# A change to a kernel

A Trainium2 kernel in raw Bass. Each change is traced through the code before it is run; then its result is given, and at the end why.

## The inputs

From the reference program:

~~~python
kernel_name = 'mk_flamingo_gated_d2_seqx_r8_f527b0'
~~~

The reference program's inputs, by name, type and shape:

~~~text
x: float32 [8, 256, 128]
ctx_1024: float32 [8, 256, 128]
itok_BxS_0_255: int32 [8, 256]
g_xattn: float32 [2]
g_ffn: float32 [2]
L0_xattn_igate_kernel: float32 [384, 8]
L0_xattn_igate_bias: float32 [8]
L0_xattn_fgate_kernel: float32 [384, 8]
L0_xattn_fgate_bias: float32 [8]
L0_ffn_q_w: float32 [1024, 128]
L0_ffn_k_w: float32 [1024, 128]
L0_ffn_v_w: float32 [64, 128, 128]
L0_ffn_o_w: float32 [64, 128, 128]
L0_ffn_sel_v_w: float32 [64, 128]
L0_ffn_sel_o_w: float32 [64, 128]
L0_ffn_route_scale: float32 [1]
L1_xattn_Wqkv: float32 [4, 384, 128]
L1_xattn_bqkv: float32 [4, 384]
L1_xattn_Wo: float32 [4, 128, 128]
L1_xattn_bo: float32 [4, 128]
L1_xattn_Wq_c: float32 [4, 128, 128]
L1_xattn_Wkv_c: float32 [4, 256, 128]
L1_xattn_Wo_c: float32 [4, 128, 128]
L1_xattn_Wg: float32 [4, 512, 128]
L1_xattn_Wu: float32 [4, 512, 128]
L1_xattn_Wd: float32 [4, 128, 512]
L1_xattn_n1: float32 [4, 128]
L1_xattn_n2: float32 [4, 128]
L1_xattn_n3: float32 [4, 128]
L1_xattn_nf: float32 [128]
L1_ffn_ln_g: float32 [128]
L1_ffn_ln_b: float32 [128]
L1_ffn_Wr: float32 [128, 7]
L1_ffn_W1: float32 [7, 128, 512]
L1_ffn_W3: float32 [7, 128, 512]
L1_ffn_W2: float32 [7, 512, 128]
L1_ffn_W1s: float32 [128, 512]
L1_ffn_W3s: float32 [128, 512]
L1_ffn_W2s: float32 [512, 128]
~~~

## The kernel

This version passes the check below. Parts that the changes do not touch are left out, as marked.

~~~python
import concourse.bass as bass
from concourse import mybir
from contextlib import ExitStack
FP32 = mybir.dt.float32
BF16 = mybir.dt.bfloat16
R32 = mybir.dt.float32r
HIGH, LOW = 0, 1
HALVES = ((HIGH, HIGH), (HIGH, LOW), (LOW, HIGH), (LOW, LOW))
ALU = mybir.AluOpType
ACT = mybir.ActivationFunctionType
AX = mybir.AxisListType
P = 128
B, S, D = 8, 256, 128
TB = S // P
NT = B * TB
NTOK = B * S
# ... lines 17 to 19 left out
class Memory:
    def __init__(self, nc, stack):
        self.nc, self.stack = nc, stack
    def sb(self, name, shape, dtype=FP32):
        return self.stack.enter_context(self.nc.sbuf_tensor(name, shape, dtype))
    def bank(self, name, dtype=FP32, cols=512):
        return self.stack.enter_context(self.nc.psum_tensor(name, [P, cols], dtype))
    def sem(self, name):
        return self.stack.enter_context(self.nc.semaphore(name))
def load_inputs(nc, k, io):
    with ExitStack() as stack:
# ... lines 31 to 34 left out
        x_in, ctx_in, g_in = m.sem("x_in"), m.sem("ctx_in"), m.sem("g_in")
        const_made, transposed = m.sem("const_made"), m.sem("ctx_transposed")
# ... lines 37 to 69 left out
        def _(act):
            act.wait_ge(g_in, 32)
            nc.scalar.activation(k.gate[:], graw[:], ACT.Tanh)
            for c in range(4):
                act.wait_ge(transposed, 4 * c + 4)
                nc.scalar.activation(k.ctxT[:, 512 * c:512 * c + 512], banks[c][:], ACT.Copy)
# ... lines 76 to 123 left out
def mlstm(nc, k, io):
    NH, HD = 8, 16
    with ExitStack() as stack:
        m = Memory(nc, stack)
        XnT = m.sb("m_XnT", [P, NTOK])
        with ExitStack() as inner:
            layer_norm(nc, k, k.X, Memory(nc, inner).sb("m_Xn", [P, NT, D]), XnT, tag="m_")
        aT, enT = m.sb("aT", [P, NT, NH]), m.sb("enT", [P, NT, NH])
        neg_max2, sel2 = m.sb("neg_max2", [NH, 2, NTOK], R32), m.sb("sel2", [NH, NH, P], R32)
        with ExitStack() as inner:
            n = Memory(nc, inner)
            neg_max, sel = n.sb("neg_max", [NH, NTOK]), n.sb("sel", [NH, NH, P])
            mlstm_gates(nc, k, io, XnT, neg_max, aT, enT, sel)
            split_halves(nc, [(neg_max, neg_max2)], [(sel, sel2)], "m")
        HO = m.sb("HO", [P, NT, NH, HD + 1])
        mlstm_heads(nc, k, io, XnT, neg_max2, aT, sel2, HO)
        mlstm_finish(nc, k, enT, HO)
def mlstm_gates(nc, k, io, XnT, neg_max, aT, enT, sel):
    NH = 8
    with ExitStack() as stack:
# ... lines 144 to 146 left out
        IG, F, T, CS, A, M = (m.sb("g_" + n, [NH, NTOK]) for n in ("IG", "F", "T", "CS", "A", "M"))
        banks = [m.bank(f"gate_bank{i}") for i in range(8)]
        w_in, projected, pre_ready, abs_ready, log_ready = (m.sem("mg_" + n) for n in ("w_in", "projected", "pre_ready", "abs_ready", "log_ready"))
        a_ready, sum_ready, en_ready, transposed = (m.sem("mg_" + n) for n in ("a_ready", "sum_ready", "en_ready", "transposed"))
        block = stack.enter_context(nc.Block())
        @block.sync
        def _(sp):
            sp.dma_start(wi[:], io["L0_xattn_igate_kernel"].rearrange("(c p) n -> p c n", p=P)).then_inc(w_in, 16)
            sp.dma_start(wf[:], io["L0_xattn_fgate_kernel"].rearrange("(c p) n -> p c n", p=P)).then_inc(w_in, 16)
            sp.dma_start(bi[:], io["L0_xattn_igate_bias"].rearrange("(n a) -> n a", a=1)).then_inc(w_in, 16)
            sp.dma_start(bf[:], io["L0_xattn_fgate_bias"].rearrange("(n a) -> n a", a=1)).then_inc(w_in, 16)
        @block.gpsimd
        def _(pool):
            nc.gpsimd.memset(sel[:], 0.0)
            pool.drain()
            nc.gpsimd.affine_select(out=sel[:], in_=sel[:], compare_op=ALU.not_equal, fill=1.0,
                                    base=0, pattern=[[-1, NH], [0, P]], channel_multiplier=1)
        @block.tensor
        def _(pe):
            pe.wait_ge(w_in, 64)
            for c in range(4):
                for g, w in enumerate((wi, wf)):
                    for part, src in enumerate((XnT, k.ctxT, k.ctxT)):
                        last = nc.tensor.matmul(banks[4 * g + c][0:NH, :], w[:, part, :], src[:, 512 * c:512 * c + 512],
                                                start=part == 0, stop=part == 2)
                    last.then_inc(projected, 1)
            pe.wait_ge(a_ready, 1)
            pe.wait_ge(en_ready, 1)
            for t in range(NT):
                nc.tensor.transpose(banks[0][:, NH * t:NH * t + NH], A[:, P * t:P * t + P], k.ident[0:NH, 0:NH])
                last = nc.tensor.transpose(banks[1][:, NH * t:NH * t + NH], M[:, P * t:P * t + P], k.ident[0:NH, 0:NH])
            last.then_inc(transposed, 1)
        @block.scalar
        def _(act):
            for c in range(4):
                act.wait_ge(projected, 2 * c + 2)
                nc.scalar.activation(IG[:, 512 * c:512 * c + 512], banks[c][0:NH, :], ACT.Identity, bias=bi[:, 0:1])
                nc.scalar.activation(F[:, 512 * c:512 * c + 512], banks[4 + c][0:NH, :], ACT.Identity, bias=bf[:, 0:1]).then_inc(pre_ready, 1)
            act.wait_ge(abs_ready, 1)
            nc.scalar.activation(T[:], T[:], ACT.Exp, scale=-1.0)
            act.drain()
            nc.scalar.activation(T[:], T[:], ACT.Ln, bias=k.ones[0:NH, 0:1]).then_inc(log_ready, 1)
            act.wait_ge(sum_ready, 1)
            nc.scalar.activation(M[:], CS[:], ACT.Exp, scale=-1.0).then_inc(en_ready, 1)
        @block.vector
        def _(dve):
            dve.wait_ge(pre_ready, 4)
            nc.vector.scalar_tensor_tensor(T[:], F[:], -1.0, F[:], ALU.mult, ALU.max).then_inc(abs_ready, 1)
            dve.wait_ge(log_ready, 1)
            nc.vector.scalar_tensor_tensor(F[:], F[:], 0.0, T[:], ALU.min, ALU.subtract)
            dve.drain()
            for b in range(B):
                row = slice(S * b, S * b + S)
                nc.vector.tensor_tensor_scan(CS[:, row], k.ones[0:NH, 0:S], F[:, row], 0.0, ALU.mult, ALU.add)
            dve.drain()
            nc.vector.tensor_tensor(A[:], IG[:], CS[:], ALU.subtract).then_inc(a_ready, 1)
            dve.drain()
            for b in range(B):
                row = slice(S * b, S * b + S)
                nc.vector.tensor_tensor_scan(M[:, row], A[:, row], A[:, row], -3e38, ALU.max, ALU.max)
            dve.drain()
            nc.vector.tensor_scalar(neg_max[:], M[:], -1.0, None, ALU.mult)
            nc.vector.tensor_tensor(CS[:], CS[:], M[:], ALU.add).then_inc(sum_ready, 1)
            dve.wait_ge(transposed, 1)
            nc.vector.tensor_copy(aT[:].rearrange("p t h -> p (t h)"), banks[0][:, 0:NT * NH])
            nc.vector.tensor_copy(enT[:].rearrange("p t h -> p (t h)"), banks[1][:, 0:NT * NH])
def split_halves(nc, pairs, exact, tag):
    with ExitStack() as stack:
        high_ready = Memory(nc, stack).sem(tag + "_high_ready")
        block = stack.enter_context(nc.Block())
        @block.scalar
        def _(act):
            for src, dst in pairs:
                nc.scalar.activation(dst[:, HIGH, :], src[:], ACT.Copy).then_inc(high_ready, 1)
            for src, dst in exact:
                nc.scalar.activation(dst[:], src[:], ACT.Copy)
        @block.vector
        def _(dve):
            for i, (src, dst) in enumerate(pairs):
                dve.wait_ge(high_ready, i + 1)
                nc.vector.tensor_tensor(dst[:, LOW, :], src[:], dst[:, HIGH, :].bitcast(FP32), ALU.subtract)
def mlstm_heads(nc, k, io, XnT, neg_max2, aT, sel2, HO):
    NH, HD = 8, 16
# ... lines 230 to 238 stand in the diff
        ex = [m.bank(f"mh_ex{i}") for i in range(2)]
        ob = m.bank("mh_out")
        split, scored, exponents, decayed, weighted, summed, stored = (
            m.sem("mh_" + n) for n in ("split", "scored", "exponents", "decayed", "weighted", "summed", "stored"))
        block = stack.enter_context(nc.Block())
        @block.sync
        def _(sp):
            sp.dma_start(k.v_w[:], io["L0_ffn_v_w"].rearrange("e d p -> d e p")).then_inc(k.experts_in, 16)
# ... lines 247 to 265 stand in the diff
                        for i, (kh, qh) in enumerate(HALVES):
                            last = nc.tensor.matmul(sc[h % 2][:, at:at + n], k16[:, h, kh, keys:keys + P], q16[:, h, qh, first:first + n],
                                                    start=i == 0, stop=i == len(HALVES) - 1)
                    last.then_inc(scored, 1)
                    for first, at, n in ((0, 0, S), (P, S, P)):
                        for half in (HIGH, LOW):
                            nc.tensor.matmul(ex[h % 2][:, at:at + n], sel2[:, h, :], neg_max2[:, half, bass.ds(b * S + first, n)], start=half == HIGH, stop=False)
                        last = nc.tensor.matmul(ex[h % 2][:, at:at + P], k.identb[:], k.causalb[:, 1, :], start=False, stop=True)
                    last.then_inc(exponents, 1)
                scores(0)
                for h in range(NH):
                    if h + 1 < NH:
                        scores(h + 1)
                    pe.wait_ge(weighted, b * NH + (h + 1))
                    c = CT[:, h % 2, :]
                    v = lambda jt: k.ctx_ones[:, bass.ds(b * TB + jt, 1), h, :].rearrange("p a d -> p (a d)")
                    o = lambda t: ob[:, (t * NH + h) * (HD + 1):(t * NH + h + 1) * (HD + 1)]
                    nc.tensor.matmul(o(0), c[:, 0:P], v(0), start=True, stop=True)
                    nc.tensor.matmul(o(1), c[:, P:S], v(0), start=True, stop=False)
                    nc.tensor.matmul(o(1), c[:, S:W], v(1), start=False, stop=True).then_inc(summed, 1)
                pe.wait_ge(stored, b + 1)
        @block.scalar
        def _(act):
            with act.Fori(0, B) as b:
                nc.scalar.activation(a_now[:], aT[:, bass.ds(b * TB, TB), :], ACT.Copy)
                act.drain()
                for h in range(NH):
                    act.wait_ge(exponents, b * NH + (h + 1))
                    if h >= 2:
                        act.wait_ge(weighted, b * NH + (h - 1))
                    nc.scalar.activation(DT[:, h % 2, 0:S], ex[h % 2][:, 0:S], ACT.Exp, bias=a_now[:, 0, h:h + 1])
                    nc.scalar.activation(DT[:, h % 2, S:W], ex[h % 2][:, S:W], ACT.Exp, bias=a_now[:, 1, h:h + 1]).then_inc(decayed, 1)
                act.wait_ge(summed, b * NH + NH)
                nc.scalar.activation(HO[:, bass.ds(b * TB, TB), :, :].rearrange("p t h d -> p (t h d)"), ob[:, 0:TB * NH * (HD + 1)], ACT.Copy).then_inc(stored, 1)
        @block.vector
        def _(dve):
            with dve.Fori(0, B) as b:
                for h in range(NH):
                    dve.wait_ge(decayed, b * NH + (h + 1))
                    if h >= 2:
                        dve.wait_ge(summed, b * NH + (h - 1))
                    nc.vector.scalar_tensor_tensor(CT[:, h % 2, :], sc[h % 2][:, 0:W], HD ** -0.5, DT[:, h % 2, :],
                                                   ALU.mult, ALU.mult).then_inc(weighted, 1)
def mlstm_finish(nc, k, enT, HO):
    NH, HD = 8, 16
    G = NT * NH
    with ExitStack() as stack:
        m = Memory(nc, stack)
        den, ms, rms = m.sb("den", [P, G]), m.sb("ms", [P, G]), m.sb("rms", [P, G])
        Hn, SQ = m.sb("Hn", [P, G, HD]), m.sb("SQ", [P, G, HD])
        ms_ready, rms_ready = m.sem("ms_ready"), m.sem("rms_ready")
        block = stack.enter_context(nc.Block())
        ho = HO[:].rearrange("p t h d -> p (t h) d")
        @block.vector
        def _(dve):
            nc.vector.scalar_tensor_tensor(den[:], ho[:, :, HD], -1.0, ho[:, :, HD], ALU.mult, ALU.max)
            dve.drain()
            nc.vector.tensor_tensor(den[:], den[:], enT[:].rearrange("p t h -> p (t h)"), ALU.max)
            dve.drain()
            nc.vector.tensor_scalar(den[:], den[:], 1e-6, None, ALU.add)
            dve.drain()
            nc.vector.reciprocal(den[:], den[:])
            dve.drain()
            nc.vector.tensor_tensor(Hn[:], ho[:, :, 0:HD], den[:].unsqueeze(2).broadcast_to([P, G, HD]), ALU.mult)
            dve.drain()
            nc.vector.tensor_tensor(SQ[:], Hn[:], Hn[:], ALU.mult)
            dve.drain()
            nc.vector.tensor_reduce(ms[:], SQ[:], AX.X, ALU.add)
            dve.drain()
            nc.vector.tensor_scalar(ms[:], ms[:], 1.0 / HD, 1e-6, ALU.mult, ALU.add).then_inc(ms_ready, 1)
            dve.wait_ge(rms_ready, 1)
            nc.vector.tensor_tensor(Hn[:], Hn[:], rms[:].unsqueeze(2).broadcast_to([P, G, HD]), ALU.mult)
            dve.drain()
            x = k.X[:].rearrange("p t d -> p (t d)")
            nc.vector.scalar_tensor_tensor(x, Hn[:].rearrange("p g d -> p (g d)"), k.gate[:, 0:1], x, ALU.mult, ALU.add)
        @block.gpsimd
        def _(pool):
            pool.wait_ge(ms_ready, 1)
            nc.gpsimd.tensor_tensor(rms[:], ms[:], k.minus_half[:, 0:G], ALU.pow).then_inc(rms_ready, 1)
def top_two(nc, dve, p, one1, one2, m1, m2, scratch, first, rev, groups, n):
# ... lines 346 to 362 left out
def switch_head(nc, k, io):
    NH, E = 8, 8
    with ExitStack() as stack:
        m = Memory(nc, stack)
        Xn, XnT = m.sb("s_Xn", [P, NT, D]), m.sb("s_XnT", [P, NTOK])
        layer_norm(nc, k, k.X, Xn, XnT, tag="s_")
        G = m.sb("router_gates", [P, NT, 2, NH, E])
        QK = m.sb("QK", [P, NH, P])
        with ExitStack() as inner:
            switch_gates(nc, k, io, Memory(nc, inner), XnT, G, QK)
        switch_attention(nc, k, io, XnT, G, QK, Xn)
# ... lines 374 to 378 left out
def switch_gates(nc, k, io, m, XnT, G, QK):
    NH, E = 8, 8
# ... lines 381 to 389 left out
    w_in, sel_t, sel_c, qk_made, logits, exped = (m.sem("sg_" + n) for n in ("w_in", "sel_t", "sel_c", "qk_made", "logits", "exped"))
# ... lines 391 to 399 left out
    def _(pe):
# ... lines 401 to 403 left out
        for t in range(NT):
            nc.tensor.matmul(banks[t // 4][:, t % 4 * P:t % 4 * P + P], XnT[:, P * t:P * t + P], selT[:],
# ... lines 406 to 441 left out
def switch_attention(nc, k, io, XnT, G, QK, out):
    NH, E = 8, 8
    STEPS = 4 * NH
    with ExitStack() as stack:
# ... lines 446 to 452 left out
        sem = lambda n: m.sem("sa_" + n)
        xb_ready, z_made, z_copied, scored, maxed = (sem(n) for n in ("xb_ready", "z_made", "z_copied", "scored", "maxed"))
        exped, turned, turn_copied, ctx_made, ctx_copied = (sem(n) for n in ("exped", "turned", "turn_copied", "ctx_made", "ctx_copied"))
        pair_made, product_made, halved, product_free, values_ready = (sem(n) for n in ("pair_made", "product_made", "halved", "product_free", "values_ready"))
        block = stack.enter_context(nc.Block())
        @block.tensor
        def _(pe):
            pe.wait_ge(k.experts_in, k.EXPERTS_IN)
            with pe.Fori(0, B) as b:
# ... lines 462 to 464 left out
                def scores(h):
# ... lines 466 to 468 left out
                    last.then_inc(scored, 1)
# ... lines 470 to 503 left out
        def _(act):
            with act.Fori(0, B) as b:
                nc.scalar.activation(xb[:], XnT[:, bass.ds(b * S, S)], ACT.Copy).then_inc(xb_ready, 1)
# ... lines 507 to 527 left out
        def _(dve):
            dve.sem_inc(product_made, 2)
            with dve.Fori(0, B) as b:
                def find_max(h):
                    dve.wait_ge(scored, b * NH + (h + 1))
# ... lines 533 to 542 left out
                def gated_values(h):
                    for t in range(TB):
                        gated(4 * h - 2 + t if h else t, G[:, bass.ds(b * TB + t, 1), 0, h, :].rearrange("p a e -> p (a e)"))
                find_max(0)
                gated_values(0)
                for h in range(NH):
# ... lines 549 to 553 left out
                    for t in range(TB):
                        nc.vector.tensor_scalar(wo[:, t, :], G[:, bass.ds(b * TB + t, 1), 1, h, :].rearrange("p a e -> p (a e)"),
# ... lines 556 to 562 left out
        def _(pool):
            pool.sem_inc(product_free, 2)
            with pool.Fori(0, B) as b:
                for n in range(STEPS):
# ... lines 567 to 576 left out
                    y = out[:, bass.ds(b * TB + t, 1), :].rearrange("p a d -> p (a d)")
# ... lines 578 to 595 left out
class DecoderConstants:
    def __init__(self, m):
        self.cos, self.sin = m.sb("cos", [P, S]), m.sb("sin", [P, S])
        self.rot = m.sb("rot", [P, P])
        self.spread = m.sb("spread", [P, 2, 2, 4, P], R32)
# ... lines 601 to 604 left out
def decoder_constants(nc, k, io, c):
    SCALE = 8 ** -0.5
    with ExitStack() as stack:
# ... lines 608 to 612 left out
        loaded, iota_made = m.sem("dc_loaded"), m.sem("dc_iota_made")
# ... lines 614 to 654 left out
def decoder_layers(nc, k, io, c, XX):
    NH, HD, PAIRS = 16, 8, B // 2
    HG, ROWS = 4, 32
    ONE = 2 * HD
    SCALE = HD ** -0.5
# ... lines 660 to 668 left out
    with ExitStack() as stack:
# ... lines 670 to 676 left out
        qs, ks = rows("qs", [P, 4, S], R32), [rows("ks", [P, 4, S], R32), rows("ks_memory", [P, 4, S], R32)]
        V = rows("V", [P, TB, NH * P], R32)
        OT, o, oT = rows("OT", [P, 4, S]), rows("o", [P, TB, D]), rows("oT", [P, S])
        qk, turned_sin = m.sb("d_qk", [P, 2, S]), m.sb("d_turned_sin", [P, 2, S])
        kc, vc = m.sb("d_kc", [P, 2, S]), m.sb("d_vc", [P, 2, TB * D])
        qc, vf = m.sb("d_qc", [P, S]), m.sb("d_vf", [P, TB * D])
        halves = m.sb("d_halves", [P, 2, 2, S], R32)
# ... lines 684 to 686 left out
        prob, probT = m.sb("d_prob", [P, 2, 512]), m.sb("d_probT", [P, 4, 2, 512], R32)
# ... lines 688 to 691 left out
        sem = lambda n: m.sem("dl_" + n)
        both = lambda n: [sem(n + str(r)) for r in range(2)]
        w_in, w_read, w_turned, w_ready, zeros_set = (sem(n) for n in ("w_in", "w_read", "w_turned", "w_ready", "zeros_set"))
        ss_ready, r_ready, h_ready, h_turned, hT_ready = (both(n) for n in ("ss_ready", "r_ready", "h_ready", "h_turned", "hT_ready"))
        qk_made, qk_biased, qk_turned, roped = (both(n) for n in ("qk_made", "qk_biased", "qk_turned", "roped"))
        mem_ready, memory_made, memory_in, memory_halved = (sem(n) for n in ("mem_ready", "memory_made", "memory_in", "memory_halved"))
# ... lines 698 to 700 left out
        scored, maxed, exped, turned, high_ready, low_ready, attended, O_copied = (
            sem(n) for n in ("scored", "maxed", "exped", "turned", "high_ready", "low_ready", "attended", "O_copied"))
# ... lines 703 to 718 left out
        def _(sp):
            with sp.Fori(0, LAYERS) as l:
                sp.wait_ge(w_read, l + 1)
                def load(at, n, name, cols):
                    w = io["L1_xattn_" + name][bass.ds(l, 1)]
# ... lines 724 to 737 left out
        def _(pe):
# ... lines 739 to 741 left out
            with pe.Fori(0, LAYERS) as l:
# ... lines 743 to 772 left out
                def turn_qk(it, r, banks):
                    pe.wait_ge(qk_biased[r], it + 1)
                    nc.tensor.matmul(banks[1][:], c.rot[:], qk[:].rearrange("p c s -> p (c s)"), start=True, stop=True).then_inc(qk_turned[r], 1)
# ... lines 776 to 789 left out
                def pair(bp, last_pair):
# ... lines 791 to 879 left out
                    def scores(turn, n):
# ... lines 881 to 884 left out
                        for t, keys_n, col in TILES[kind]:
# ... lines 886 to 890 left out
                            else:
                                last = nc.tensor.matmul(A[n % 2][:, col:col + keys_n], k.identb[:],
                                                        c.blocked[:, bass.ds(bp * (2 * TB) + (r * TB + t), 1), :].rearrange("p a s -> p (a s)"),
                                                        start=False, stop=True)
                        last.then_inc(scored, 1)
                    def weighted(turn, n):
# ... lines 897 to 910 left out
                    for turn in range(4):
                        kind = TURNS[turn][1]
                        for n in range(NH):
# ... lines 914 to 922 left out
                            if at >= 2:
                                weighted((at - 2) // NH, (at - 2) % NH)
                            steps_after(turn, n)
                    def last_weighted():
                        for n in (NH - 2, NH - 1):
                            pe.wait_ge(low_ready, it * (4 * NH) + (3 * NH + n + 1))
                            weighted(3, n)
# ... lines 930 to 938 left out
                with pe.Fori(0, PAIRS - 1) as bp:
# ... lines 940 to 942 left out
        def _(act):
            act.sem_inc(O_copied, 1)
            with act.Fori(0, LAYERS) as l:
# ... lines 946 to 948 left out
                nc.scalar.activation(norm_w[:], c.norms[:, :, bass.ds(l, 1)].rearrange("p n a -> p (n a)"), ACT.Copy)
                nc.scalar.activation(bias[:], c.bias_qk[:, bass.ds(l, 1), :].rearrange("p a n -> p (a n)"), ACT.Copy)
# ... lines 951 to 960 left out
                def copy_qk(it, r, bank):
                    act.wait_ge(qk_made[r], it + 1)
                    nc.scalar.activation(qk[:, 0, :], bank[:, 0:S], ACT.Identity, scale=SCALE, bias=bias[:, 0:1])
                    nc.scalar.activation(qk[:, 1, :], bank[:, S:2 * S], ACT.Identity, bias=bias[:, 1:2]).then_inc(qk_biased[r], 1)
# ... lines 965 to 974 left out
                def pair(bp, last_pair):
# ... lines 976 to 1036 left out
                    nc.scalar.activation(mem[:], k.ctxT[:, bass.ds(bp * (2 * S), 2 * S)], ACT.Copy).then_inc(mem_ready, 1)
# ... lines 1038 to 1060 left out
                with act.Fori(0, PAIRS - 1) as bp:
# ... lines 1062 to 1064 left out
        def _(pool):
# ... lines 1066 to 1068 left out
            def split(dst, src, shape):
# ... lines 1070 to 1073 left out
            def split_values(it, r, kind):
# ... lines 1075 to 1080 left out
                for kt in range(TB):
                    nc.gpsimd.tensor_tensor(value_slots(r, kt, 0, HD), by_place(src[:, P * kt:P * kt + P]), one, ALU.mult)
                pool.drain()
                for kt in range(TB):
                    last = nc.gpsimd.tensor_tensor(value_slots(r, kt, HD, HD), by_place(src[:, P * kt:P * kt + P]),
                                                   value_slots(r, kt, 0, HD).bitcast(FP32), ALU.subtract)
                last.then_inc(values_ready[r], 1)
            def first(it, r):
                split_values(it, r, SELF)
                pool.wait_ge(roped[r], it + 1)
                split(lambda half: halves[:, :, half, :], qk[:], [P, 2, S]).then_inc(halved[r], 1)
            def pair(it, last_pair):
# ... lines 1093 to 1095 left out
                split(lambda half: halves[:, :, half, :], kc[:], [P, 2, S]).then_inc(memory_halved, 1)
                for r in range(2):
# ... lines 1098 to 1100 left out
                    split(lambda half: halves[:, QUERIES, half, :], qc[:], [P, S]).then_inc(halved[r], 1)
# ... lines 1102 to 1106 left out
            with pool.Fori(0, LAYERS) as l:
                root(l * PAIRS, 0, 0)
                first(l * PAIRS, 0)
                with pool.Fori(0, PAIRS - 1) as bp:
# ... lines 1111 to 1113 left out
        def _(dve):
# ... lines 1115 to 1121 left out
            with dve.Fori(0, LAYERS) as l:
                def row(bp, r):
                    return XX[:, bass.ds(bp * (2 * TB) + r * TB, TB), :]
# ... lines 1125 to 1138 left out
                def rope(it, r, bank):
# ... lines 1140 to 1142 left out
                    nc.vector.tensor_tensor(qk[:], qk[:], wide(c.cos[:]), ALU.mult)
                    dve.drain()
                    nc.vector.tensor_tensor(qk[:], qk[:], turned_sin[:], ALU.add).then_inc(roped[r], 1)
# ... lines 1146 to 1150 left out
                def pair(bp, last_pair):
                    it = l * PAIRS + bp
                    def normalise(r, a):
                        dve.wait_ge(O_turned[r], it * 2 + (a + 1))
                        wide = [G[t][:].rearrange("p (n w) -> p n w", w=ROWS) for t in range(TB)]
                        of_heads = lambda t, first: wide[t][:, :, first:first + HD].rearrange("p (j q) d -> p j q d", j=4)
# ... lines 1157 to 1160 left out
                        for t in range(TB):
                            nc.vector.tensor_tensor(by_place(proj[:, t]), by_place(proj[:, t]), of_heads(t, HD), ALU.add)
                        dve.drain()
                        for t in range(TB):
                            last = nc.vector.tensor_tensor(by_place(o[r][:, t]), by_place(proj[:, t]),
                                                           rec[:, t].rearrange("p (j q) -> p j q", j=4).unsqueeze(3).broadcast_to([P, 4, 4, HD]), ALU.mult)
                        last.then_inc(o_ready[r], 1)
                    def add_out(r, a):
                        dve.wait_ge(projected[r], it * 2 + (a + 1))
                        y = G[1][:, 0:TB * D].rearrange("p (t d) -> p t d", t=TB)
                        if a == SELF:
                            nc.vector.tensor_tensor(proj[:], y, c.bias_o[:, bass.ds(l, 1), :].broadcast_to([P, TB, D]), ALU.add)
# ... lines 1173 to 1221 left out
                    def find_max(turn, n):
                        kind = TURNS[turn][1]
                        dve.wait_ge(scored, it * (4 * NH) + (turn * NH + n + 1))
# ... lines 1225 to 1253 left out
                nc.vector.tensor_copy(bias_v[:], c.bias_v[:, bass.ds(l, 1), :].rearrange("p a d -> p (a d)"))
# ... lines 1255 to 1258 left out
                with dve.Fori(0, PAIRS - 1) as bp:
                    pair(bp, False)
                pair(PAIRS - 1, True)
def decoder_end(nc, k, c, XX):
    with ExitStack() as stack:
        m = Memory(nc, stack)
        SQ, ss, r = m.sb("e_SQ", [P, NT, D]), m.sb("e_ss", [P, NT]), m.sb("e_r", [P, NT])
        ss_ready, r_ready = m.sem("e_ss_ready"), m.sem("e_r_ready")
# ... lines 1267 to 1284 left out
def moe(nc, k, io):
    with ExitStack() as stack:
        m = Memory(nc, stack)
        hT = m.sb("f_hT", [P, NTOK])
# ... lines 1289 to 1292 left out
        with ExitStack() as inner:
            n = Memory(nc, inner)
            loaded = n.sem("f_loaded")
# ... lines 1296 to 1314 left out
def moe_router(nc, k, hT, wr, weight):
    E = 7
    with ExitStack() as stack:
# ... lines 1318 to 1323 left out
        before, beforeb, allb = m.sb("r_before", [P, P]), m.sb("r_beforeb", [P, P], BF16), m.sb("r_allb", [P, P], BF16)
        total, through = m.sb("r_total", [P, 2 * NT, E]), m.sb("r_through", [P, 2 * NT, E])
        lb, rb, tb = m.bank("r_logit_bank"), m.bank("r_rank_bank"), m.bank("r_total_bank")
        made, logits, diff_ready, exp_ready, one_ready, ranked = (m.sem("r_" + n) for n in ("made", "logits", "diff_ready", "exp_ready", "one_ready", "ranked"))
# ... lines 1328 to 1383 left out
def moe_experts(nc, k, io, hT, weight, acc):
    E, F, N = 8, 4, 512
    CH = NTOK // N
    STEPS = 2 * CH
    with ExitStack() as stack:
# ... lines 1389 to 1392 left out
        w_in = [m.sem("x_w_in0"), m.sem("x_w_in1")]
        made, tanhed, acted, y_made, scaled, added = (m.sem("x_" + n) for n in ("made", "tanhed", "acted", "y_made", "scaled", "added"))
        block = stack.enter_context(nc.Block())
        @block.sync
        def _(sp):
            with sp.Fori(0, E // 2) as e2:
                for s in range(2):
                    e = e2 * 2 + s
                    sp.wait_ge(added, e * CH + CH)
                    sp.dma_start(W1[:, s], io["experts_W1"][bass.ds(e, 1)].rearrange("a d (f p) -> d (a f) p", p=P)).then_inc(w_in[s], 16)
                    sp.dma_start(W3[:, s], io["experts_W3"][bass.ds(e, 1)].rearrange("a d (f p) -> d (a f) p", p=P)).then_inc(w_in[s], 16)
                    sp.dma_start(W2[:, s], io["experts_W2"][bass.ds(e, 1)].rearrange("a (f p) d -> p (a f) d", p=P)).then_inc(w_in[s], 16)
        @block.tensor
        def _(pe):
            with pe.Fori(0, E // 2) as e2:
# ... lines 1408 to 1430 left out
        def _(act):
            with act.Fori(0, E // 2) as e2:
# ... lines 1433 to 1436 left out
        def _(dve):
            dve.sem_inc(acted, 2)
            dve.sem_inc(scaled, 2)
            with dve.Fori(0, E // 2) as e2:
# ... lines 1441 to 1448 left out
                def weigh(i):
# ... lines 1450 to 1452 left out
                    nc.vector.tensor_tensor(scaled_y[:, i % 2], Y[i % 2][:].rearrange("p (t d) -> p t d", t=4),
                                            weight[:, 4 * c:4 * c + 4, bass.ds(e2 * 2 + s, 1)].broadcast_to([P, 4, D]), ALU.mult).then_inc(scaled, 1)
# ... lines 1455 to 1460 left out
        def _(pool):
            nc.gpsimd.memset(acc[:], 0.0)
            pool.drain().then_inc(added, 2 * CH)
            with pool.Fori(0, E // 2) as e2:
# ... lines 1465 to 1468 left out
class Kept:
    EXPERTS_IN = 32
    def __init__(self, nc, stack):
        m = Memory(nc, stack)
        self.X = m.sb("X", [P, NT, D])
        self.ctxT = m.sb("ctxT", [P, NTOK])
# ... lines 1475 to 1480 left out
        self.norm_sems = [m.sem("norm_" + n) for n in ("var_ready", "rstd_ready", "normed", "transposed")]
        self.norms = self.norms_turned = 0
def build(nc, io, out):
    with ExitStack() as stack:
        k = Kept(nc, stack)
        load_inputs(nc, k, io)
        with ExitStack() as inner:
            m = Memory(nc, inner)
            k.v_w, k.o_w, k.experts_in = m.sb("v_w", [P, 64, P]), m.sb("o_w", [P, 64, P]), m.sem("experts_in")
# ... lines 1490 to 1494 left out
def store(nc, k, out):
    with ExitStack() as stack:
        stored = Memory(nc, stack).sem("out_stored")
        block = stack.enter_context(nc.Block())
        @block.sync
        def _(sp):
            sp.dma_start(out.rearrange("b (t p) d -> p (b t) d", p=P), k.X[:]).then_inc(stored, 16)
            sp.wait_ge(stored, 16)
# ... lines 1503 to 1539 left out
~~~

## The check

Each version is built for the chip and then run in the instruction-level simulator with its race detector on. The run must end, and the outputs must be finite and agree with the reference within bounds. A version can fail by a data race, a semaphore race, a deadlock, NaN or inf, wrong values, a read of memory that it has not written, or a refusal by the build. The simulator fills memory that was never written with NaN and refuses most reads of bytes that still belong to an earlier tile.

## Change 1, to the kernel above

~~~diff
--- before.py
+++ after.py
@@ -230,9 +230,10 @@
     W = S + P
     with ExitStack() as stack:
         m = Memory(nc, stack)
-        XnT2, ctxT2 = m.sb("XnT2", [P, 2, NTOK], R32), m.sb("ctxT2", [P, 2, NTOK], R32)
-        split_halves(nc, [(XnT, XnT2), (k.ctxT, ctxT2)], [], "qk")
-        q16, k16 = m.sb("q16", [HD, NH, 2, S], R32), m.sb("k16", [HD, NH, 2, S], R32)
+        qk2 = m.sb("qk2", [P, 4, NTOK], R32)
+        split_halves(nc, [(XnT, qk2[:, 0:2, :]), (k.ctxT, qk2[:, 2:4, :])], [], "qk")
+        qk16 = m.sb("qk16", [HD, NH, 4, S], R32)
+        q16, k16 = qk16[:, :, 0:2, :], qk16[:, :, 2:4, :]
         a_now = m.sb("a_now", [P, TB, NH])
         DT, CT = m.sb("DT", [P, 2, W]), m.sb("CT", [P, 2, W])
         sc = [m.bank(f"mh_sc{i}") for i in range(2)]
@@ -247,19 +248,19 @@
             sp.dma_start(k.o_w[:], io["L0_ffn_o_w"].rearrange("e p d -> p e d")).then_inc(k.experts_in, 16)
         @block.gpsimd
         def _(pool):
-            def bring(b):
+            def bring(b, h):
+                pool.dma_start(qk16[:, h, :, :], qk2[HD * h:HD * h + HD, :, bass.ds(b * S, S)]).then_inc(split, 16)
+            for h in range(NH):
+                bring(0, h)
+            with pool.Fori(1, B) as b:
                 for h in range(NH):
-                    pool.dma_start(q16[:, h, :, :], XnT2[HD * h:HD * h + HD, :, bass.ds(b * S, S)]).then_inc(split, 16)
-                    pool.dma_start(k16[:, h, :, :], ctxT2[HD * h:HD * h + HD, :, bass.ds(b * S, S)]).then_inc(split, 16)
-            bring(0)
-            with pool.Fori(1, B) as b:
-                pool.wait_ge(scored, b * NH)
-                bring(b)
+                    pool.wait_ge(scored, b * NH + (h + 1 - NH))
+                    bring(b, h)
         @block.tensor
         def _(pe):
             with pe.Fori(0, B) as b:
-                pe.wait_ge(split, b * (32 * NH) + 32 * NH)
                 def scores(h):
+                    pe.wait_ge(split, b * (16 * NH) + 16 * (h + 1))
                     if h >= 2:
                         pe.wait_ge(weighted, b * NH + (h - 1))
                     for keys, first, at, n in ((0, 0, 0, S), (P, P, S, P)):
~~~

### Trace

1. The diff, hunk by hunk.
   - Hunk 1: `XnT2` and `ctxT2`, each [P, 2, NTOK] R32, become one `qk2` [P, 4, NTOK]. `q16` and `k16`, each [16, 8, 2, 256], become `qk16` [16, 8, 4, 256] with two sliced views. `split_halves` now receives slices as destinations.
   - Hunk 2, Pool part: two DMAs per head become one, each adding 16 to `split`. Later batches wait per head on `scored` instead of once per batch.
   - Hunk 2, PE part: the wait `b * (32 * NH) + 32 * NH` at the batch top goes. `scores(h)` gains `pe.wait_ge(split, b * (16 * NH) + 16 * (h + 1))`.

2. Space. Two buffers of 2*2048*4 = 16384 bytes per partition become one of 32768. Two of 8*2*256*4 = 16384 become one of 32768. There is no growth.

3. Who writes `qk2`? `split_halves` runs over the pairs. For XnT the destination is `qk2[:, 0:2, :]`, so `dst[:, HIGH, :]` with HIGH = 0 is plane 0 and `dst[:, LOW, :]` is plane 1. For ctxT the planes are 2 and 3. The ScalarE copy writes the R32 high part and increments `high_ready`. The Vector subtraction waits `i + 1` and reads that plane as FP32. All four planes are written, with disjoint bytes per pair. The helper's Block ends before the next Block's DMAs begin, as it did for the old names. `exact` is empty, so no missing source is used.

4. Are the DMA operands legal? The destination `qk16[:, h, :, :]` is [16, 4, 256] at partitions 0 to 15. The source `qk2[HD*h:HD*h+HD, :, bass.ds(b*S, S)]` is [16, 4, 256] at partitions 16h to 16h+15. For h = 7 the source is 112 to 127. The partition comes only from dim 0, and both dtypes are R32. The last batch reads columns 1792 to 2047, in bounds.

5. Do the views give matmul the right planes? `q16[:, h, qh, ...]` picks planes 0 and 1, split from XnT. `k16[:, h, kh, ...]` picks planes 2 and 3, split from ctxT. Roles and halves match the old ones, and the operand start partition remains 0.

6. Is the overwrite protected? For batch b, head h, Pool waits `scored >= 8b + h - 7`.
   - b=1, h=0 waits for 1: PE has incremented once, after the score matmuls of batch 0, head 0.
   - b=1, h=7 waits for 8, after batch 0, head 7.
   - b=4, h=3 waits for 28, which is batch 3, head 3.
   - b=7, h=7 waits for 56, batch 6, head 7.
   `last.then_inc(scored, 1)` sits on the last score matmul of the head, and matmuls complete in program order. The write-after-read on `qk16[:, h]` closes for each head.

7. Can the waits cycle? PE at b=1, h=0 needs `split >= 144`, the ninth DMA, which needs `scored >= 1`. That is met early in batch 0. At b=7, h=7 PE needs 7*128 + 128 = 1024, and the total is 64 DMAs * 16 = 1024. Each head's DMA depends only on the same head one batch earlier, so no cycle appears.

8. Does `split >= 16` on PE mean that head 0 has landed? In the prologue, `for h in range(NH): bring(0, h)` issues eight DMAs with no wait among them, all on `split`. Full completion makes 128, while the new first wait is for 16, the second for 32, and so on. The page "DMA: Bandwidth & Descriptors" of the Trainium skill states that a DMA's 16 increments come from engines that finish independently, that DMAs through one engine are not ordered in their writes, and that two in-flight DMAs sharing one semaphore let a later one's increments satisfy the wait meant for an earlier one. With eight in flight, a value of 16 may be eight from head 0 and eight from head 1. It may even be all sixteen from head 5.

9. Does queue order rescue it? All eight DMAs issue from Pool, but issue order is not completion order. The destination's slowest dimension is 16 partitions, so the work can spray over 16 engines. The strongly ordered increment orders the data of its own engine only. Nothing requires every engine to finish head 0 before some engine finishes head 1. Hence `split >= 16` can be met by different increments, and head 0's matmul reads `qk16[:, 0]` while its DMA may still be writing.

10. What did the removed wait supply? The former PE wait was 256 for b=0, the sum of all sixteen increments of 16 in that batch. Pool then waited `scored >= 8` before issuing batch 1, and that count implies PE had passed 256. No later DMA was in flight at any wait, and only the complete sum could satisfy it. The intermediate waits lose both properties.

11. Does a later batch close the gap? For b=1, h=0, Pool waits only for `scored >= 1`. At that point PE has been released at 16, or 32 if ahead, while heads 2 to 7 of batch 0 may be in flight. The ninth DMA then adds to the same semaphore. PE's batch 0, head 7 wait for 128 can also be met partly by the ninth DMA's increments in place of head 7's. The middle and last batches repeat the pattern: at b=4, h=3 the wait is for 576, with DMAs of heads 4 to 7 and possibly batch 5 contributing.

12. Neighbours. The other semaphores `exponents`, `decayed`, `weighted`, `summed` and `stored` keep their counts and waits. The bank reuse wait `weighted >= b*8 + (h-1)` still guards `sc[h % 2]`. `k.experts_in` receives only its two loads (32) and is untouched. No new PSUM access appears.

13. Weighing. Names, planes, bounds, space, overwrite protection and progress all close. What stays open is the intermediate threshold on `split` with several DMAs in flight. It is present from PE's first wait, before any matmul of this block. It is primarily a semaphore whose wait different increments can satisfy; the unordered read of `qk16` follows from it. Values could still come out right in a run where the DMAs finish in order, but the race detector looks at the ordering itself. The forecast is a semaphore race at `pe.wait_ge(split, ...)`, with a data race on `qk16` as the second possibility.

Verdict before the run: it fails with a semaphore race (chance of passing: 7 in 100).

### Result

The version failed with a semaphore race.

~~~text
SemaphoreRace: PE (I-558) waits for semaphore $121 mh_split >= 16, which can be met by Pool (I-451) (incremented it to 16) and also by Pool (I-458) (incremented it to 128): on hardware the wait may pass after either.
~~~

## Trying a fix

Step 8 found it: PE (I-558) is the `split` wait of `scores(0)`, threshold 16. Pool I-451, reaching 16, and I-458, reaching 128, fit the prologue's first and eighth `bring(0, h)`. Each head needs its own semaphore, on which at most one DMA is in flight.

~~~diff
--- before.py
+++ after.py
@@ -240,6 +240,7 @@
         ex = [m.bank(f"mh_ex{i}") for i in range(2)]
         ob = m.bank("mh_out")
-        split, scored, exponents, decayed, weighted, summed, stored = (
-            m.sem("mh_" + n) for n in ("split", "scored", "exponents", "decayed", "weighted", "summed", "stored"))
+        split = [m.sem(f"mh_split{h}") for h in range(NH)]
+        scored, exponents, decayed, weighted, summed, stored = (
+            m.sem("mh_" + n) for n in ("scored", "exponents", "decayed", "weighted", "summed", "stored"))
         block = stack.enter_context(nc.Block())
         @block.sync
@@ -250,5 +251,5 @@
         def _(pool):
             def bring(b, h):
-                pool.dma_start(qk16[:, h, :, :], qk2[HD * h:HD * h + HD, :, bass.ds(b * S, S)]).then_inc(split, 16)
+                pool.dma_start(qk16[:, h, :, :], qk2[HD * h:HD * h + HD, :, bass.ds(b * S, S)]).then_inc(split[h], 16)
             for h in range(NH):
                 bring(0, h)
@@ -261,5 +262,5 @@
             with pe.Fori(0, B) as b:
                 def scores(h):
-                    pe.wait_ge(split, b * (16 * NH) + 16 * (h + 1))
+                    pe.wait_ge(split[h], b * 16 + 16)
                     if h >= 2:
                         pe.wait_ge(weighted, b * NH + (h - 1))
~~~

PE waits for 16(b + 1) on `split[h]`, exactly the full sum of that head's DMAs so far. Pool issues the next only after `scored` shows that PE has passed this wait and read the slice. After batch 7 each stands at 128. Seven more semaphores are needed, of the 256 on the core, of which some are reserved. The main remaining risk is a second fault behind the first; the per-head `scored` waits were recounted and hold. Chance of passing: 92 in 100.

The patched version passed the check.

The pass confirms that waits on `split[h]` for `b * 16 + 16` remove the reported race and that no second fault lay behind it in this check; the patched version was not run on a chip. The patch cures the fault: each semaphore has at most one DMA in flight. It keeps the merged buffers, the single DMA per head and the per-head `scored` waits, at the cost of seven more semaphores.

## Why change 1 failed

The deciding rule is in the Trainium skill's "DMA: Bandwidth & Descriptors": a DMA's 16 increments come from engines that finish independently, and DMAs in flight that share a semaphore can fill each other's count. On hardware PE could read stale bytes of `qk16`; the version was not run there. Before the change, PE waited for the full batch sum, and Pool held back the next batch until `scored` reached `b * NH`, so partial counts never released PE.

The trace in hindsight. The forecast was right. Step 8 decided it, by setting eight unwaited DMAs on one semaphore against a first wait for 16; step 10 correctly explained why the old total of 256 was safe. One sentence of step 8 goes too far: the first sixteen increments cannot all come from head 5. All eight DMAs come from Pool, so all 16 engines post an increment for each of them, in ring order, and on every engine the strongly ordered increment of head 0 lands before that of head 5. The mix of head 0 and head 1 in the same step is possible and is enough for the race. The result settles the doubt about intermediate thresholds for the first wait on `split`. The later examples, such as 576 at b = 4, h = 3, follow the same rule but are not named by the message. The second possibility, an unordered read of `qk16`, was not reported, and the patched version does not have it, since each head waits on its own semaphore.

To carry over. When one wait for the full sum of several in-flight DMAs is split into waits for partial counts, look at each wait for the DMAs on that semaphore that it does not count. Each of them must be ordered after the wait, or after the completion of the DMAs that the wait counts. If one is ordered after neither, the partial count does not identify which DMA has landed.
